# A change to a kernel

A Trainium2 kernel in raw Bass. Each change is traced through the code before it is run; then its result is given, and at the end why.

## The inputs

From the reference program:

~~~python
kernel_name = 'mk_seq_postln_d2_jaxref_r8_ff1b58'
~~~

The reference program's inputs, by name, type and shape:

~~~text
L0_attn_x: float32 [2, 512, 512]
L0_attn_wq: float32 [512, 4096]
L0_attn_wk: float32 [512, 1024]
L0_attn_wv: float32 [512, 1024]
L0_attn_wo: float32 [4096, 512]
L0_ffn_w1: float32 [1792, 512]
L0_ffn_mean_w1: float32 [1792, 512]
L0_ffn_w2: float32 [512, 1792]
L0_ffn_mean_w2: float32 [512, 1792]
L0_ffn_w3: float32 [1792, 512]
L0_ffn_mean_w3: float32 [1792, 512]
L1_attn_Wq: float32 [512, 512]
L1_attn_Wk: float32 [128, 512]
L1_attn_Wv: float32 [128, 512]
L1_attn_Wo: float32 [512, 512]
L1_ffn_Wg: float32 [1376, 512]
L1_ffn_Wu: float32 [1376, 512]
L1_ffn_Wd: float32 [512, 1376]
L1_ffn_ag: float32 [1376]
L1_ffn_au: float32 [1376]
L1_ffn_ad: float32 [512]
~~~

## The kernel

This version passes the check below. Parts that the changes do not touch are left out, as marked.

~~~python
import math
from contextlib import ExitStack
import numpy as np
import concourse.bass as bass
from concourse import mybir
F32 = mybir.dt.float32
F32R = mybir.dt.float32r
ALU = mybir.AluOpType
ACT = mybir.ActivationFunctionType
AX = mybir.AxisListType
P = 128
D = 512
DC = D // P
BATCH, SEQ = 2, 512
TOK = BATCH * SEQ
TT = TOK // P
QT = SEQ // P
# ... lines 18 to 21 left out
KVH1, G1, HD1 = 8, 4, 16
# ... lines 23 to 43 left out
def build_kernel(nc, x, attn0_w, ffn0_w, mean_w, attn1_w, ffn1_w, ad_rows, quant, consts, rope0, rope1, out):
    ctx = ExitStack()
    with ctx:
# ... lines 47 to 56 left out
        AR1 = ctx.enter_context(nc.sbuf_tensor("AR1", [P, 10240], F32R))
        BF = ctx.enter_context(nc.sbuf_tensor("BF", [P, 15360], F32))
        PS = ctx.enter_context(nc.psum_tensor("PS", [P, 8, 512], F32))
        scr = nc.dram_tensor("rope_scratch", (BATCH, 5, 2, P, SEQ), F32, kind="Internal").ap()
        def f32(view):
            return view.bitcast(F32)
# ... lines 63 to 105 left out
        V = AR[:, 20480:22528].rearrange("p (r s j k) -> p r s j k", r=2, s=2, j=QT)
# ... lines 107 to 120 left out
        kst = AR1[:, 0:4096].rearrange("p (h k) -> p h k", h=KVH1)
        OT1 = AR1[:, 4096:5120].rearrange("p (s h k) -> p s h k", s=2, h=4)
        ident_r, mask_r = AR1[:, 5120:5248], AR1[:, 5248:5376]
# ... lines 124 to 126 left out
        Vz = BF[:, 8192:12800].rearrange("p (j k) -> p j k", j=QT)
# ... lines 128 to 136 left out
        st = {n: small[:, 16 * k:16 * k + 16] for k, n in enumerate(names16)}
# ... lines 138 to 175 left out
        def turn_pe(pe, k):
            for t in range(TT):
                pe.wait_ge(T["fed"], TT * k + t + 1)
                wait(pe, T["low"], TT * k + t - 1 if t >= 2 else TT * k)
# ... lines 180 to 182 left out
            pe.wait_ge(T["low"], TT * (k + 1))
# ... lines 184 to 189 left out
        def turn_dve(dve, k, t):
            dve.wait_ge(T["high"], TT * k + t + 1)
            nc.vector.tensor_tensor(xT[:, 1, :, t * P:(t + 1) * P],
                                    PS[:, t % 2, :].rearrange("p (c k) -> p c k", c=DC),
                                    f32(xT[:, 0, :, t * P:(t + 1) * P]), ALU.subtract).then_inc(T["low"], 1)
# ... lines 195 to 225 left out
        T = names("turn", "fed", "turned", "high", "low")
        N = names("norm", "stats", "aggr", "var", "sqrt")
        A0 = names("a0", "raw_qkv", "raw_wo", "wq_hi", "wq_lo", "wk_hi", "wk_lo", "wv_hi", "wv_lo", "wo_hi", "wo_lo",
                   "scores", "masked", "maxed", "negmax", "exp", "rinv", "pnorm", "turned", "pt_hi", "pt_lo", "pv",
                   "o_hi", "o_lo", "yproj", "yadd", "vproj", "vcopy", "vturned", "v_hi", "v_lo",
                   "mean_in0", "mean_in1", "mean_d", "mean_abs", "mean_sum", "coeff_ps", "coeff")
        R0 = names("r0", "proj", "swap", "cos", "sin", "rot", "hi", "lo")
        NU = BATCH * QT
        def head_item(h):
            return 0 if h == 0 else h + 1
        def w_piece(kind, h, layer1=False):
            if layer1:
                src, dst = w_piece(kind, h)
                return src, W1["q"][:, :, h] if kind == "q" else W1[kind]
# ... lines 240 to 246 left out
        def split_hi(act, A, kind, g, h=0):
            src, dst = w_piece(kind, h, A is not A0)
            wait(act, A["raw_wo"] if kind == "o" else A["raw_qkv"], 16 * (g + 1))
            if A is A0:
# ... lines 251 to 254 left out
                elif kind == "v":
                    wait(act, A0["vproj"], 2 * g)
                else:
                    wait(act, A0["yproj"], NU * g)
            nc.scalar.activation(dst[:, 0], src, ACT.Copy).then_inc(A[f"w{kind}_hi"], 1)
        def split_lo(pool, A, kind, g, h=0):
            src, dst = w_piece(kind, h, A is not A0)
            pool.wait_ge(A[f"w{kind}_hi"], (4 * g + h if kind == "q" else g) + 1)
            nc.gpsimd.tensor_tensor(dst[:, 1], src, f32(dst[:, 0]), ALU.subtract).then_inc(A[f"w{kind}_lo"], 1)
        PIECES = {0: [("q", 0, 1), ("k", 0, 1)], 1: [("o", 0, 0)], 2: [("q", 1, 1), ("v", 0, 1)],
                  3: [("q", 2, 1)], 4: [("q", 3, 1)]}
        def upcoming(g, u, last_group):
            b, j = u // QT, (u + 1) % QT
# ... lines 268 to 280 left out
        def rope_act1(act, r, src, slot):
            act.wait_ge(R0["proj"], r + 1)
            wait(act, R0["rot"], r - 1)
            nc.scalar.activation(qs[0:64, slot, :], src[64:128, :], ACT.Copy)
            nc.scalar.activation(qs[64:128, slot, :], src[0:64, :], ACT.Copy).then_inc(R0["swap"], 1)
# ... lines 286 to 309 left out
        def pe_v(pe, g, bb, b, r):
# ... lines 311 to 313 left out
            mm3(PS[:, 7, :], lambda a, c: Wv[:, a, c, :], lambda m, c: xT[:, m, c, b * SEQ:(b + 1) * SEQ], DC)\
                .then_inc(A0["vproj"], 1)
        def pe_vturn(pe, bb):
            pe.wait_ge(A0["vcopy"], bb + 1)
            for j in range(QT):
                last = nc.tensor.transpose(PS[:, 7, j * P:(j + 1) * P], vtmp[:, j * P:(j + 1) * P], ident)
            last.then_inc(A0["vturned"], 1)
        def pe_attn0(pe):
            def body(g, first, last_group):
                for u in range(NU):
                    b, i = u // QT, u % QT
# ... lines 325 to 334 left out
                    if not (first and u == 0):
                        turn_p(n - 1, (u - 1) % QT)
# ... lines 337 to 341 left out
                    if not (first and u == 0):
                        pv(n - 1, (u - 1) % QT, ((u - 1) // QT) % 2)
# ... lines 344 to 381 left out
            turn_p(n - 1, QT - 1)
            oproj(n - 2, KVH0 - 1)
            pv(n - 1, QT - 1, 1)
# ... lines 385 to 387 left out
        def act_attn0(act):
# ... lines 389 to 391 left out
            def vcopy(bb):
                act.wait_ge(A0["vproj"], bb + 1)
                nc.scalar.activation(vtmp, PS[:, 7, :], ACT.Copy).then_inc(A0["vcopy"], 1)
            def v_hi(bb, b):
                act.wait_ge(A0["vturned"], bb + 1)
                nc.scalar.activation(V[:, b, 0], PS[:, 7, :].rearrange("p (j k) -> p j k", j=QT), ACT.Copy)\
# ... lines 398 to 426 left out
            def body(g, first, last_group):
                for u in range(NU):
                    b, i = u // QT, u % QT
                    n = NU * g + u
                    tb, nb, ng, j, has_next = upcoming(g, u, last_group)
                    if not (first and u == 0):
                        pt_hi(n - 1, (u - 1) % QT)
# ... lines 434 to 462 left out
            pt_hi(n - 1, QT - 1)
            o_hi(n - 1)
        def pool_attn0(pool):
# ... lines 466 to 495 left out
            def body(g, first, last_group):
                for u in range(NU):
                    b, i = u // QT, u % QT
# ... lines 499 to 515 left out
        def dve_attn0(dve):
# ... lines 517 to 530 left out
            def v_lo(bb, b):
                dve.wait_ge(A0["v_hi"], bb + 1)
                nc.vector.tensor_tensor(V[:, b, 1], PS[:, 7, :].rearrange("p (j k) -> p j k", j=QT),
# ... lines 534 to 557 left out
            def body(g, first, last_group):
                for u in range(NU):
                    b, i = u // QT, u % QT
# ... lines 561 to 569 left out
                    src = PS[:, 0:2, :].rearrange("p a (h k) -> p (a h) k", h=2)[:, :, k0 * P:256]
                    nc.vector.tensor_tensor(Sm[:, u % 2, :, k0 * P:256], src,
                                            mask0[:, k0 * P:256].unsqueeze(1).to_broadcast([P, G0, (2 - k0) * P]),
                                            ALU.add).then_inc(A0["masked"], 1)
                    if not (first and u == 0):
                        pt_lo(n - 1, (u - 1) % QT)
# ... lines 576 to 602 left out
            pt_lo(n - 1, QT - 1)
# ... lines 604 to 728 left out
                ffn_w13_hi(act, F, j, s)
            def w2_hi(j, s):
                wait(act, F["down"], TT * (j - 1))
                nc.scalar.activation(W2[:, s, 0], raww[:, s, 0, 1024:1536], ACT.Copy).then_inc(F["w2_hi"], 1)
            def silu(j, b, tile_scale):
                act.wait_ge(F["gate"], 2 * j + b + 1)
                wait(act, F["h"], 2 * (j - 1) + b + 1)
                nc.scalar.activation(sg[:, b], PS[:, 2 * b, :], ACT.Silu, scale=tile_scale).then_inc(F["silu"], 1)
            def h_hi(j, s, b):
                act.wait_ge(F["h"], 2 * j + b + 1)
                wait(act, F["down"], TT * (j - 1))
                nc.scalar.activation(hT[:, s, 0, b * SEQ:(b + 1) * SEQ], hh[:, b], ACT.Copy).then_inc(F["h_hi"], 1)
            if not diff:
                w13_hi(0, 0)
            def body(j, s, first, last=False):
                w2_hi(j, s)
                sc = 1.0 if diff else scale_g[:, s]
                silu(j, 0, sc)
                if not last:
                    sign(j + 1, 1 - s)
                h_hi(j, s, 0)
                silu(j, 1, sc)
                if not last:
                    w13_hi(j + 1, 1 - s)
                h_hi(j, s, 1)
            tiles(act, nt - 1, body)
            body(nt - 1, (nt - 1) % 2, False, True)
        def dve_ffn(dve, F, nt, diff, k):
            def combine(j, s):
                if diff:
                    ffn_combine(dve, F, j, s)
            def h(j, s, b):
                dve.wait_ge(F["silu"], 2 * j + b + 1)
                wait(dve, F["h_lo"], 2 * (j - 1) + b + 1)
                if diff:
                    ins = nc.vector.tensor_tensor(hh[:, b], PS[:, 2 * b + 1, :], sg[:, b], ALU.mult)
                else:
                    ins = nc.vector.scalar_tensor_tensor(hh[:, b], PS[:, 2 * b + 1, :], scale_u[:, s],
                                                         sg[:, b], ALU.mult, ALU.mult)
                ins.then_inc(F["h"], 1)
            def yadd(j, t):
                dve.wait_ge(F["down"], TT * j + t + 1)
                nc.vector.tensor_tensor(y[:, t, :], PS[:, 4 + t % 4, :], y[:, t, :], ALU.add).then_inc(F["yadd"], 1)
            def body(j, s, first, last=False):
                h(j, s, 0)
                if not last:
                    combine(j + 1, 1 - s)
                h(j, s, 1)
                if not first:
                    for t in range(TT):
                        yadd(j - 1, t)
            tiles(dve, nt - 1, body)
            body(nt - 1, (nt - 1) % 2, False, True)
            for t in range(TT):
                yadd(nt - 1, t)
                if t >= 1:
                    norm_stats(dve, k, t - 1, t - 1, F["yadd"], TT * (nt - 1) + t)
            norm_stats(dve, k, TT - 1, TT - 1, F["yadd"], TT * nt)
        def pe_ffn(pe, F, nt):
            def gate(j, s, b):
                pe.wait_ge(F["w13_lo"], j + 1)
                wait(pe, F["h"], 2 * (j - 1) + b + 1)
                for m in range(2):
                    last = mm3(PS[:, 2 * b + m, :], lambda a, c: W13[:, s, a, m, c, :],
                               lambda q, c: xT[:, q, c, b * SEQ:(b + 1) * SEQ], DC)
                last.then_inc(F["gate"], 1)
            def down(j, s):
                pe.wait_ge(F["w2_lo"], j + 1)
                pe.wait_ge(F["h_lo"], 2 * j + 2)
                for t in range(TT):
                    wait(pe, F["yadd"], TT * j + t - 3)
                    mm3(PS[:, 4 + t % 4, :], lambda a, c: hT[:, s, a, t * P:(t + 1) * P],
                        lambda q, c: W2[:, s, q, :], 1).then_inc(F["down"], 1)
            def body(j, s, first):
                gate(j, s, 0)
                gate(j, s, 1)
                if not first:
                    down(j - 1, 1 - s)
# ... lines 807 to 813 stand in the diff
        NI = 5 * BATCH
        NB = 2 * TT
        TILES1 = [0, 1, 2, 3, 5, 6, 7, 4]
        def tile_of(x):
            n = x // 2
            i = TILES1[n] % QT if x < NB else 0
            return n, i, x % 2, (i + 1) * P
        def before(x):
            return sum(1 for v in range(x) if tile_of(v)[1] > 0)
        def stat_keys(i):
            return P * min(i, 2)
        def scored(x, h):
# ... lines 826 to 833 stand in the diff
            assert NT0 % 2 == 0 and WO0 == 2 * FCOLS
            sp.wait_ge(F0["w2_lo"], NT0 - 1)
            sp.dma_start(raw[:, 0:WO0], attn1_w[:, 0:WO0]).then_inc(A1["raw_qkv"], 16)
            sp.wait_ge(F0["yadd"], TT * NT0)
            sp.dma_start(raw[:, WO0:WCOLS], attn1_w[:, WO0:WCOLS]).then_inc(A1["raw_wo"], 16)
            sp.dma_start(AF[:, rope1_at:rope1_at + 1024], rope1).then_inc(A1["tables"], 16)
            sp.dma_start(ztab, quant[:, 0:6]).then_inc(A1["mask"], 16)
            sp.dma_start(at_tau, quant[:, 8:24]).then_inc(A1["mask"], 16)
            sp.dma_start(at_gap, quant[:, 24:40]).then_inc(A1["mask"], 16)
            sp.dma_start(bigs, consts[:, 896:1536]).then_inc(A1["mask"], 16)
            sp.dma_start(mask0[:, 0:P], consts[:, 768:896]).then_inc(A1["mask"], 16)
            for r in range(NI):
                b, j = r // 5, r % 5
                sp.wait_ge(R1["lo"], r + 1)
                for s in range(2):
                    sp.dma_start(scr[b, j, s], f32(rq[:, r % 2, s, :])).then_inc(A1[f"stored{r % 2}"], 16)
            sp.wait_ge(A1["v"], TT)
            for s in range(2):
                sp.wait_ge(A1[f"stored{s}"], 16 * NI)
            for x in range(NB):
                n, i, hf, W = tile_of(x)
# ... lines 855 to 874 stand in the diff
                if j < 4:
                    pe.wait_ge(A1["wq_lo"], j + 1)
                else:
                    pe.wait_ge(A1["wk_lo"], 1)
                wait(pe, R1["cos"], r - 1)
                w = W1["q"][:, :, j] if j < 4 else W1["k"]
                mm3(PS[:, 6 + r % 2, :], lambda a, c: w[:, a, c, :], lambda m, c: xT[:, m, c, b * SEQ:(b + 1) * SEQ],
                    DC).then_inc(R1["proj"], 1)
                t = r - 2
                if t < 0:
                    continue
                pe.wait_ge(A1["wv_lo"], 1)
                wait(pe, A1["v"], t - 1)
                mm3(PS[:, 4 + t % 2, 0:P], lambda a, c: xT[:, a, c, t * P:(t + 1) * P],
                    lambda m, c: W1["v"][:, m, c, :], DC).then_inc(A1["vproj"], 1)
            pe.wait_ge(A1["mask_r"], 6)
            def slot(k):
                wait(pe, A1["ring_free"], k - 3)
# ... lines 893 to 900 stand in the diff
                    for h in two:
                        nc.tensor.matmul(slot(scored(x, h))[:, 0:W], qst[x % 3][0:48, h, :],
                                         kst[0:48, 4 * hf + h // G1, 0:W], start=True, stop=False)
                    for h in two:
                        nc.tensor.matmul(slot(scored(x, h))[:, W - P:W], ident_r, mask_r, start=False, stop=True)\
                            .then_inc(A1["ring_full"], 1)
            def lists(x, h):
                n, i, hf, W = tile_of(x)
                q, k = qst[x % 3][:, h, :], kst[:, 4 * hf + h // G1, 0:W]
                mark = above[:, h % 3, 0:W]
                if h % 8 == 0:
                    pe.wait_ge(A1["kneg"], 2 * (n // QT) + hf + 1)
                over = slot(listed(x, h, 1))
                nc.tensor.matmul(over[:, 0:W], ident_b, less_big[:, 0:W], start=True, stop=False)
                pe.wait_ge(A1["above"], 16 * before(x) + h + 1)
                nc.tensor.matmul(over[:, 0:W], big_b, mark, start=False, stop=False)
                under = slot(listed(x, h, 0))
                nc.tensor.matmul(under[:, 0:W], negbig_b, mark, start=True, stop=False)
                nc.tensor.matmul(under[:, W - P:W], ident_r, mask_r, start=False, stop=False)
                nc.tensor.matmul(under[:, 0:W], q[0:48], k[0:48], start=False, stop=True).then_inc(A1["ring_full"], 1)
                nc.tensor.matmul(over[:, 0:W], q[64:112], k[64:112], start=False, stop=True).then_inc(A1["ring_full"], 1)
            def values(x, q):
                n, i, hf, W = tile_of(x)
                pe.wait_ge(A1["pnorm"], 4 * x + q + 1)
                for kb in range(i + 1):
                    tn = tcount(x, q, kb)
                    wait(pe, A1["pt"], tn - 1)
                    for h in range(G1):
                        last = nc.tensor.transpose(PS[:, 4 + tn % 2, h * P:(h + 1) * P],
                                                   P1[:, q % 2, h, kb * P:(kb + 1) * P], ident)
                    last.then_inc(A1["turned"], 1)
                    if kb >= 1:
                        product(x, q, kb - 1)
                product(x, q, i)
            def product(x, q, kb):
                n, i, hf, W = tile_of(x)
                tn = tcount(x, q, kb)
                kv = 4 * hf + q
                pe.wait_ge(A1["pt"], tn + 1)
                if kv == 0 and kb == 0:
                    pe.wait_ge(A1["vz"], n // QT + 1)
                    wait(pe, A1["o_lo"], n)
                nc.tensor.matmul(PS[:, 6, :], Vz[:, kb, kv * P:(kv + 1) * P], PT1[:, tn % 2, :],
                                 start=(kv == 0 and kb == 0), stop=(kv == KVH1 - 1 and kb == i))\
                    .then_inc(A1["pv"], 1)
            def project(n):
                pe.wait_ge(A1["wo_lo"], 1)
                pe.wait_ge(A1["o_lo"], n + 1)
                wait(pe, A1["yadd"], n)
                mm3(PS[:, 7, :], lambda a, c: OT1[:, a, c, :], lambda m, c: W1["o"][:, m, c, :], G1)\
                    .then_inc(A1["yproj"], 1)
            for x in range(-1, NB + 2):
                xp = x - 1
                for h in range(16):
                    if 0 <= xp < NB and tile_of(xp)[1] > 0:
                        lists(xp, h)
                    if h == 11 and xp >= 1 and (xp - 1) % 2:
                        project((xp - 1) // 2)
                if x + 1 < NB:
                    scores(x + 1, 0)
                if 0 <= xp < NB and tile_of(xp)[1] > 0:
                    pe.wait_ge(A1["cut"], before(xp) + 1)
                    nc.tensor.matmul(PS[:, 7, 0:1], ones, flag_row, start=True, stop=True)\
                        .then_inc(A1["flag_ps"], 1)
                for q in range(4):
                    if x + 1 < NB and q < 3:
                        scores(x + 1, q + 1)
                    if 0 <= xp < NB:
                        values(xp, q)
        def act_weights1(act):
            act.wait_ge(F0["gate"], 2 * NT0)
            for h in range(4):
                split_hi(act, A1, "q", 0, h)
            act.wait_ge(F0["down"], TT * NT0)
            for k in ("k", "v"):
                split_hi(act, A1, k, 0)
        def act_attn1(act):
            split_hi(act, A1, "o", 0)
            def swap(r):
                src = PS[:, 6 + r % 2, :]
                act.wait_ge(R1["proj"], r + 1)
                wait(act, R1["rot"], r - 1)
                nc.scalar.activation(qs[0:64, r % 2, :], src[64:128, :], ACT.Copy)
                nc.scalar.activation(qs[64:128, r % 2, :], src[0:64, :], ACT.Copy).then_inc(R1["swap"], 1)
            swap(0)
            for r in range(NI):
# ... lines 987 to 994 left out
                act.wait_ge(A1["vproj"], t + 1)
                nc.scalar.activation(Vc[:, t, :], PS[:, 4 + t % 2, 0:P], ACT.Copy).then_inc(A1["v"], 1)
            act.wait_ge(A1["vproj"], TT)
            act.wait_ge(A1["mask"], 80)
            nc.scalar.activation(ident_r, ident, ACT.Copy).then_inc(A1["mask_r"], 1)
            nc.scalar.activation(mask_r, mask0[:, 0:P], ACT.Copy).then_inc(A1["mask_r"], 1)
            nc.scalar.activation(ident_b, ident, ACT.Copy).then_inc(A1["mask_r"], 1)
            nc.scalar.activation(less_big, bigs[:, 0:SEQ], ACT.Copy).then_inc(A1["mask_r"], 1)
            nc.scalar.activation(big_b, bigs[:, SEQ:SEQ + P], ACT.Copy).then_inc(A1["mask_r"], 1)
            nc.scalar.activation(negbig_b, bigs[:, SEQ:SEQ + P], ACT.Copy, scale=-1.0).then_inc(A1["mask_r"], 1)
            def count(x, r):
                n, i, hf, W = tile_of(x)
                act.wait_ge(A1["thr"], ROUNDS * before(x) + r + 1)
                first = 16 * ((ROUNDS - 1) * before(x) + r)
                for h in range(16):
                    wait(act, A1["acc"], first + h - 1)
                    nc.scalar.activation(junk[h % 2][:, 0:W], S1[x % 2][:, h, 0:W], ACT.Sign,
                                         bias=st["nthr"][:, x % 2, h:h + 1],
                                         accum_out=acc[:, ACC_OF[r], h:h + 1]).then_inc(A1["acc"], 1)
            def exp(x, q):
                n, i, hf, W = tile_of(x)
                act.wait_ge(A1["nmax"], x + 1)
                un = 4 * x + q
                if un >= 2:
                    xx, qq = (x, q - 2) if q >= 2 else (x - 1, q + 2)
                    act.wait_ge(A1["turned"], tcount(xx, qq, tile_of(xx)[1]) + 1)
                for h in range(G1):
                    hd = 4 * q + h
                    kw = {} if i > 0 else {"accum_out": rsum1[:, hd:hd + 1]}
                    last = nc.scalar.activation(P1[:, q % 2, h, 0:W], S1[x % 2][:, hd, 0:W], ACT.Exp,
                                                bias=st["nmax"][:, x % 2, hd:hd + 1], scale=SCALE1, **kw)
                last.then_inc(A1["exp"], 1)
            def pt(x, q):
                for kb in range(tile_of(x)[1] + 1):
                    tn = tcount(x, q, kb)
                    act.wait_ge(A1["turned"], tn + 1)
                    wait(act, A1["pv"], tn - 1)
                    nc.scalar.activation(PT1[:, tn % 2, :], PS[:, 4 + tn % 2, :], ACT.Copy).then_inc(A1["pt"], 1)
            for x in range(0, NB + 2):
                xp = x - 1
                search, shown = x < NB and tile_of(x)[1] > 0, 0 <= xp < NB
                if search:
                    count(x, 0)
                if x >= 3 and x % 2:
                    n = (x - 3) // 2
                    act.wait_ge(A1["pv"], tcount(x - 1, 0, 0))
                    wait(act, A1["yproj"], n)
                    nc.scalar.activation(OT1[:, 0], PS[:, 6, :].rearrange("p (h k) -> p h k", h=4), ACT.Copy)\
                        .then_inc(A1["o_hi"], 1)
                if shown:
                    exp(xp, 0)
                if search:
                    count(x, 1)
                if shown:
                    exp(xp, 1)
                if search:
                    count(x, 2)
                if shown:
                    act.wait_ge(A1["tau"], xp + 1)
                    pt(xp, 0)
                    exp(xp, 2)
                    pt(xp, 1)
                    exp(xp, 3)
                    pt(xp, 2)
                    pt(xp, 3)
        def pool_attn1(pool):
            for h in range(4):
                split_lo(pool, A1, "q", 0, h)
            for k in ("k", "v", "o"):
                split_lo(pool, A1, k, 0)
            pool.wait_ge(A1["tables"], 16)
            for r in range(NI):
                pool.wait_ge(R1["swap"], r + 1)
                nc.gpsimd.tensor_tensor(qs[:, r % 2, :], qs[:, r % 2, :], stab, ALU.mult).then_inc(R1["sin"], 1)
            def norm(x, q):
                n, i, hf, W = tile_of(x)
                pool.wait_ge(A1["rinv"], 4 * x + q + 1)
                sl = P1[:, q % 2, :, 0:W]
                nc.gpsimd.tensor_tensor(sl, sl, rinv1[:, 4 * q:4 * q + 4].unsqueeze(2).to_broadcast([P, G1, W]),
# ... lines 1074 to 1080 stand in the diff
            negate(0, 1)
            for x in range(NB):
                for q in range(4):
                    norm(x, q)
                if x in (2 * QT - 2, 2 * QT - 1):
                    pool.wait_ge(A1["pnorm"], 4 * x + 4)
                    negate(1, x % 2)
        def dve_attn1(dve):
            v = nc.vector
            nc.vector.memset(Vz, 0.0).then_inc(A1["tiny"], 1)
            dve.wait_ge(A1["tables"], 16)
            def cos(r):
                dve.wait_ge(R1["swap"], r + 1)
                wait(dve, R1["rot"], r)
                v.tensor_tensor(tcos, PS[:, 6 + r % 2, :], ctab, ALU.mult).then_inc(R1["cos"], 1)
            cos(0)
            for r in range(NI):
                dve.wait_ge(R1["sin"], r + 1)
                dve.wait_ge(R1["cos"], r + 1)
                wait(dve, R1["hi"], r)
                wait(dve, R1["lo"], r)
                v.tensor_tensor(rot, tcos, qs[:, r % 2, :], ALU.add).then_inc(R1["rot"], 1)
                if r + 1 < NI:
                    cos(r + 1)
                dve.wait_ge(R1["hi"], r + 1)
                v.tensor_tensor(rq[:, r % 2, 1, :], rot, f32(rq[:, r % 2, 0, :]), ALU.subtract)\
                    .then_inc(R1["lo"], 1)
            dve.wait_ge(A1["v"], TT)
            dve.wait_ge(A1["wo_lo"], 1)
            dve.wait_ge(A1["mask"], 80)
            dve.wait_ge(A1["mask_r"], 6)
            for s in range(2):
                dve.wait_ge(A1[f"stored{s}"], 16 * NI)
            v.memset(gap, 1.0).then_inc(A1["tiny"], 1)
            tiny = [2]
            def step(ins):
                ins.then_inc(A1["tiny"], 1)
                tiny[0] += 1
                dve.wait_ge(A1["tiny"], tiny[0])
            def evac(x, q):
                n, i, hf, W = tile_of(x)
                if x >= 2:
                    dve.wait_ge(A1["exp"], 4 * (x - 2) + q + 1)
                    if tile_of(x - 2)[1] > 0:
                        dve.wait_ge(A1["final"], 4 * before(x - 2) + q + 1)
                for h in range(4 * q, 4 * q + 4):
                    k = scored(x, h)
                    dve.wait_ge(A1["ring_full"], k + 1)
                    v.tensor_scalar(S1[x % 2][:, h, 0:W], PS[:, k % 4, 0:W], 0.0, TAKEN, ALU.add, ALU.max,
                                    accum_out=st["rmax"][:, x % 2, h:h + 1]).then_inc(A1["ring_free"], 1)
                if i > 0:
                    for h in range(4 * q, 4 * q + 4):
                        dve.wait_ge(A1["ring_free"], scored(x, h) + 1)
                        v.bn_stats(stat6[:, h, :], S1[x % 2][:, h, 0:stat_keys(i)]).then_inc(A1["stat"], 1)
            def start(x):
                n, i, hf, W = tile_of(x)
                dve.wait_ge(A1["ring_free"], scored(x, 15) + 1)
                v.tensor_scalar(st["nmax"][:, x % 2], st["rmax"][:, x % 2], -SCALE1, None, ALU.mult)\
                    .then_inc(A1["nmax"], 1)
                if i == 0:
                    return
                N = stat_keys(i)
                dve.wait_ge(A1["stat"], 16 * before(x) + 16)
                me, mo, ve, vo = (stat6[:, :, k] for k in (1, 4, 2, 5))
                step(v.tensor_tensor(st["msum"], me, mo, ALU.add))
                step(v.tensor_tensor(st["mdiff"], me, mo, ALU.subtract))
                step(v.tensor_tensor(st["mdiff"], st["mdiff"], st["mdiff"], ALU.mult))
                step(v.tensor_tensor(st["vsum"], ve, vo, ALU.add))
                step(v.scalar_tensor_tensor(st["vsum"], st["mdiff"], N / 4.0, st["vsum"], ALU.mult, ALU.add))
                step(v.scalar_tensor_tensor(st["spread"], st["msum"], -0.5, st["rmax"][:, x % 2], ALU.mult, ALU.add))
                step(v.tensor_scalar(st["spread"], st["spread"], 0.36, 1e-30, ALU.mult, ALU.max))
                step(v.reciprocal(st["scaled"], st["spread"]))
                step(v.scalar_tensor_tensor(st["vsum"], st["vsum"], 1.0 / N, st["scaled"], ALU.mult, ALU.mult))
                step(v.tensor_tensor(st["spread"], st["spread"], st["vsum"], ALU.add))
                step(v.tensor_scalar(st["step"], st["spread"], ztab[:, i - 1:i], None, ALU.mult))
                step(v.tensor_scalar(st["nslope"], st["spread"], ztab[:, 2 + i:3 + i], None, ALU.mult))
                v.scalar_tensor_tensor(st["nthr"][:, x % 2], st["msum"], -0.5, st["step"], ALU.mult, ALU.add)\
                    .then_inc(A1["thr"], 1)
            def update(x, r):
                n, i, hf, W = tile_of(x)
# ... lines 1161 to 1182 left out
            def mark(x, h):
                n, i, hf, W = tile_of(x)
# ... lines 1185 to 1188 left out
            def pick(x, h):
                W = tile_of(x)[3]
                for side in range(2):
                    k = listed(x, h, side)
                    dve.wait_ge(A1["ring_full"], k + 1)
                    v.max(best[:, h, SIDE * side:SIDE * side + SIDE], PS[:, k % 4, 0:W]).then_inc(A1["ring_free"], 1)
            def cut(x):
                n, i, hf, W = tile_of(x)
                missing, below, over = st["square"], st["err"], st["scaled"]
                rows = missing.unsqueeze(2).to_broadcast([P, 16, 16])
                dve.wait_ge(A1["above"], 16 * (before(x) + 1))
                step(v.tensor_scalar(missing, acc[:, 2], -1.0, float(TOPK), ALU.mult, ALU.add))
                step(v.tensor_tensor(hit, at_tau.unsqueeze(1).to_broadcast([P, 16, 16]), rows, ALU.is_equal))
                dve.wait_ge(A1["ring_free"], listed(x, 15, 1) + 1)
                step(v.tensor_tensor(val, hit, best, ALU.mult))
                step(v.tensor_reduce(below, val[:, :, 0:SIDE], AX.X, ALU.add))
                step(v.tensor_reduce(over, val[:, :, SIDE:2 * SIDE], AX.X, ALU.add))
                step(v.tensor_tensor(st["tau"][:, x % 2], below, over, ALU.subtract))
                step(v.tensor_tensor(gap[:, :, 0:WINDOW], best[:, :, 0:WINDOW], best[:, :, 1:WINDOW + 1], ALU.is_gt))
                step(v.tensor_tensor(hit, at_gap.unsqueeze(1).to_broadcast([P, 16, 16]), rows, ALU.is_equal))
                step(v.tensor_tensor(val, hit, gap, ALU.mult))
                v.tensor_reduce(flag_row, val.rearrange("p h s -> p (h s)"), AX.X, ALU.add).then_inc(A1["cut"], 1)
            def resolve(x):
                n, i, hf, W = tile_of(x)
                dve.wait_ge(A1["flag_ps"], before(x) + 1)
                step(v.tensor_copy(flag_int, PS[0:1, 7, 0:1]))
                good = dve.value_load(flag_int)
                with dve.If(good != RESOLVED):
                    dve.wait_ge(A1["exp"], 4 * x + 2)
                    for h in range(16):
                        row, wk = S1[x % 2][:, h, 0:W], work[:, 0:W]
                        v.tensor_copy(wk, row)
                        dve.drain()
                        with dve.Fori(0, TOPK // 8):
                            v.max(best[:, h, 0:8], wk)
                            dve.drain()
                            v.match_replace(wk, best[:, h, 0:8], wk, TAKEN)
                            dve.drain()
                        v.tensor_scalar(wk, wk, TAKEN, DROPPED, ALU.not_equal, ALU.mult)
                        dve.drain()
                        v.tensor_tensor(row, row, wk, ALU.add)
                        dve.drain()
                    v.memset(st["tau"][:, x % 2], -1.0e38)
                    dve.drain()
                v.tensor_copy(flag_row, flag_row).then_inc(A1["tau"], 1)
            def final(x, q):
                n, i, hf, W = tile_of(x)
                dve.wait_ge(A1["exp"], 4 * x + q + 1)
                if i > 0:
                    for h in range(4 * q, 4 * q + 4):
                        pr = P1[:, q % 2, h % 4, 0:W]
                        last = v.scalar_tensor_tensor(pr, S1[x % 2][:, h, 0:W], st["tau"][:, x % 2, h:h + 1], pr,
                                                      ALU.is_ge, ALU.mult, accum_out=rsum1[:, h:h + 1])
                    last.then_inc(A1["final"], 1)
                    dve.wait_ge(A1["final"], 4 * before(x) + q + 1)
                v.reciprocal(rinv1[:, 4 * q:4 * q + 4], rsum1[:, 4 * q:4 * q + 4]).then_inc(A1["rinv"], 1)
            for x in range(-1, NB + 2):
                xp = x - 1
                topk = 0 <= xp < NB and tile_of(xp)[1] > 0
                done = (x - 3) // 2 if x >= 3 and x % 2 else -1
                search = 0 <= x < NB and tile_of(x)[1] > 0
                if topk:
                    mark(xp, 0)
                    mark(xp, 1)
                for h in range(16):
                    if topk:
                        if h + 2 < 16:
                            mark(xp, h + 2)
                        pick(xp, h)
                    if search and h in (6, 14):
                        update(x, (h - 6) // 8)
                    if done >= 0 and h == 7:
                        dve.wait_ge(A1["o_hi"], done + 1)
                        v.tensor_tensor(OT1[:, 1], PS[:, 6, :].rearrange("p (h k) -> p h k", h=4), f32(OT1[:, 0]),
                                        ALU.subtract).then_inc(A1["o_lo"], 1)
                    if done >= 0 and h == 15:
                        dve.wait_ge(A1["yproj"], done + 1)
                        t = TILES1[done]
                        v.tensor_tensor(y[:, t, :], PS[:, 7, :], y[:, t, :], ALU.add).then_inc(A1["yadd"], 1)
                        norm_stats(dve, 3, done, t, A1["yadd"], done + 1)
                if topk:
                    cut(xp)
                if 0 <= xp < NB and xp % (2 * QT) == 0:
                    b = xp // (2 * QT)
                    if b > 0:
                        dve.wait_ge(A1["pv"], tcount(xp, 0, 0))
                    dve.wait_ge(A1["tiny"], 1)
# ... lines 1276 to 1281 stand in the diff
                    v.memset(st["tau"][:, xp % 2], 0.0).then_inc(A1["tau"], 1)
# ... lines 1283 to 1294 stand in the diff
        def _(sp):
            for t in range(TT):
                sp.dma_start(y[:, t, :], x[t * P:(t + 1) * P, :]).then_inc(s_x, 16)
            sp.dma_start(ident, consts[:, 0:128]).then_inc(s_const, 16)
            sp.dma_start(mask0, consts[:, 128:384]).then_inc(s_const, 16)
            sp.dma_start(AF[:, base + WCOLS:base + WCOLS + 1024], rope0).then_inc(s_const, 16)
            sp_attn0(sp)
            def free0(sp, slot):
                assert 2 * FCOLS <= WCOLS
                if slot == 0:
                    for k, count in (("q", G0), ("k", 1), ("v", 1), ("o", 1)):
                        sp.wait_ge(A0[f"w{k}_lo"], count * KVH0)
                else:
                    sp.wait_ge(A0["mean_abs"], 6 * KVH0)
                    sp.wait_ge(A0["yadd"], NU * KVH0)
            sp_ffn(sp, F0, NT0, ffn0_w, True, free0)
            sp_attn1(sp)
            def free1(sp, slot):
                if slot == 1:
                    return
                sp.wait_ge(A1["yadd"], TT)
                sp.dma_start(adrow, ad_rows).then_inc(F1["ad"], 16)
            sp_ffn(sp, F1, NT1, ffn1_w, False, free1)
            for t in range(TT):
                sp.wait_ge(T["fed"], TT * 4 + t + 1)
                sp.dma_start(out[t * P:(t + 1) * P, :], y[:, t, :]).then_inc(s_out, 16)
            sp.wait_ge(s_out, 16 * TT)
        @block.tensor
        def _(pe):
            pe.wait_ge(s_const, 16 * CONST_DMAS)
            turn_pe(pe, 0)
            pe.wait_ge(s_ready, 1)
            pe_attn0(pe)
            turn_pe(pe, 1)
            pe_ffn(pe, F0, NT0)
            turn_pe(pe, 2)
            pe_attn1(pe)
            turn_pe(pe, 3)
            pe_ffn(pe, F1, NT1)
        @block.scalar
        def _(act):
            turn_act(act, 0)
            act_attn0(act)
            ffn_sign(act, F0, 0, 0)
            norm_act(act, 1)
            ffn_w13_hi(act, F0, 0, 0)
            turn_act(act, 1)
            act_ffn(act, F0, NT0, True)
            act_weights1(act)
            norm_act(act, 2)
            turn_act(act, 2)
            act_attn1(act)
            norm_act(act, 3)
            turn_act(act, 3)
            act.wait_ge(F1["ad"], 16)
            act_ffn(act, F1, NT1, False)
            norm_act(act, 4)
        @block.gpsimd
        def _(pool):
            pool_attn0(pool)
            pool_ffn(pool, F0, NT0, True)
            pool_attn1(pool)
            pool.wait_ge(F1["ad"], 16)
            pool_ffn(pool, F1, NT1, False)
        @block.vector
        def _(dve):
            nc.vector.memset(ones, 1.0).then_inc(s_ready, 1)
            for t in range(TT):
                dve.wait_ge(s_x, 16 * TT)
                nc.vector.tensor_copy(nwt[:, 0:1], y[:, t, 0:1]).then_inc(T["fed"], 1)
                dve.wait_ge(T["fed"], t + 1)
            for t in range(TT):
                turn_dve(dve, 0, t)
            dve_attn0(dve)
            def first_weights():
                dve.wait_ge(A0["coeff"], 1)
                ffn_combine(dve, F0, 0, 0)
            norm_dve(dve, 1, meanwhile=first_weights)
# ... lines 1373 to 1379 left out
def _constants():
# ... lines 1381 to 1394 left out
    f1 = (np.float32(1.0) / np.float32(10000.0) ** (np.arange(0, HD1, 2, dtype=np.float32) / np.float32(HD1)))
# ... lines 1396 to 1404 left out
def _quantiles():
    q = np.arange(P)[:, None] + P * np.arange(1, QT)[None, :] + 1.0
# ... lines 1407 to 1416 left out
def _layout(i):
# ... lines 1418 to 1434 left out
    def heads_last(w, n):
        return w.reshape(n // 8, 8, HD1, D).transpose(0, 2, 1, 3).reshape(n // 8 * P, D)
# ... lines 1437 to 1439 left out
    o1 = a("L1_attn_Wo").T.reshape(KVH1, G1, HD1, D).transpose(0, 2, 1, 3).reshape(P, G1 * D)
# ... lines 1441 to 1461 left out
~~~

## The check

Each version is built for the chip and then run in the instruction-level simulator with its race detector on. The run must end, and the outputs must be finite and agree with the reference within bounds. A version can fail by a data race, a semaphore race, a deadlock, NaN or inf, wrong values, a read of memory that it has not written, or a refusal by the build. The simulator fills memory that was never written with NaN and refuses most reads of bytes that still belong to an earlier tile.

## Change 1, to the kernel above

~~~diff
--- before.py
+++ after.py
@@ -807,7 +807,8 @@
             tiles(pe, nt, body)
             down(nt - 1, (nt - 1) % 2)
         A1 = names("a1", "raw_qkv", "raw_wo", "wq_hi", "wq_lo", "wk_hi", "wk_lo", "wv_hi", "wv_lo", "wo_hi", "wo_lo",
-                   "tables", "vproj", "v", "vz", "stored0", "stored1", "kst0", "kst1", "qst0", "qst1", "qst2", "mask", "mask_r",
+                   "tables", "vproj", "v", "vz", "stored0", "stored1", "kst00", "kst01", "kst02", "kst03",
+                   "kst10", "kst11", "kst12", "kst13", "qst0", "qst1", "qst2", "mask", "mask_r",
                    "ring_full", "ring_free", "kneg", "above", "tiny", "stat", "nmax", "thr", "acc", "cut", "tau",
                    "flag_ps", "exp", "final", "rinv", "pnorm", "turned", "pt", "pv", "o_hi", "o_lo", "yproj", "yadd")
         R1 = names("r1", "proj", "swap", "cos", "sin", "rot", "hi", "lo")
@@ -826,8 +827,8 @@
             return 16 * x + 32 * before(x - 1) + h
         def listed(x, h, side):
             return 16 * min(x + 2, NB) + 32 * before(x) + 2 * h + side
-        def keys_read(x):
-            return (listed(x, 15, 1) if tile_of(x)[1] > 0 else scored(x, 15)) + 1
+        def keys_read(x, h=15):
+            return (listed(x, h, 1) if tile_of(x)[1] > 0 else scored(x, h)) + 1
         def tcount(x, q, kb):
             return sum(4 * (tile_of(v)[1] + 1) for v in range(x)) + q * (tile_of(x)[1] + 1) + kb
         def sp_attn1(sp):
@@ -855,20 +856,21 @@
                 b = n // QT
                 if x >= 3:
                     sp.wait_ge(A1["ring_full"], keys_read(x - 3))
-                if n % QT == 0:
-                    if x >= 2:
-                        sp.wait_ge(A1["ring_full"], keys_read(x - 2))
-                    for low in (0, 64):
-                        for a, s in enumerate((0, 1, 0)):
-                            src = scr[b, 4, s].rearrange("(c h) t -> c h t", c=HD1)
-                            sp.dma_start(f32(kst[low + a * HD1:low + (a + 1) * HD1, 4 * hf:4 * hf + 4]),
-                                         src[:, 4 * hf:4 * hf + 4]).then_inc(A1[f"kst{hf}"], 16)
                 for low in (0, 64):
                     for j in range(2):
                         for a, s in enumerate((0, 0, 1)):
                             src = scr[b, 2 * hf + j, s].rearrange("(c h) t -> c h t", c=HD1)
                             sp.dma_start(f32(qst[x % 3][low + a * HD1:low + (a + 1) * HD1, 8 * j:8 * j + 8]),
                                          src[:, :, i * P:(i + 1) * P]).then_inc(A1[f"qst{x % 3}"], 16)
+                if n % QT == 0:
+                    for g in range(4):
+                        if x >= 2:
+                            sp.wait_ge(A1["ring_full"], keys_read(x - 2, G1 * g + G1 - 1))
+                        for low in (0, 64):
+                            for a, s in enumerate((0, 1, 0)):
+                                src = scr[b, 4, s].rearrange("(c h) t -> c h t", c=HD1)
+                                sp.dma_start(f32(kst[low + a * HD1:low + (a + 1) * HD1, 4 * hf + g]),
+                                             src[:, 4 * hf + g]).then_inc(A1[f"kst{hf}{g}"], 16)
         def pe_attn1(pe):
             for r in range(NI):
                 b, j = r // 5, r % 5
@@ -893,8 +895,8 @@
                 return PS[:, k % 4]
             def scores(x, q):
                 n, i, hf, W = tile_of(x)
+                pe.wait_ge(A1[f"kst{hf}{q}"], 96 * (n // QT + 1))
                 if q == 0:
-                    pe.wait_ge(A1[f"kst{hf}"], 96 * (n // QT + 1))
                     pe.wait_ge(A1[f"qst{x % 3}"], 16 * 12 * (x // 3 + 1))
                 for pair in range(2 * q, 2 * q + 2):
                     two = (2 * pair, 2 * pair + 1)
@@ -1074,7 +1076,8 @@
                                         ALU.mult).then_inc(A1["pnorm"], 1)
             def negate(b, hf):
                 k = kst[64:112, 4 * hf:4 * hf + 4]
-                pool.wait_ge(A1[f"kst{hf}"], 96 * (b + 1))
+                for g in range(4):
+                    pool.wait_ge(A1[f"kst{hf}{g}"], 96 * (b + 1))
                 nc.gpsimd.tensor_scalar(k, f32(k), -1.0, None, ALU.mult).then_inc(A1["kneg"], 1)
                 pool.wait_ge(A1["kneg"], 2 * b + hf + 1)
             negate(0, 0)
@@ -1276,6 +1279,8 @@
                     dst = Vz.rearrange("p j (v c) -> p j v c", c=P + HD1)[:, :, :, 0:HD1]
                     src = Vc[:, b * QT:(b + 1) * QT, :].rearrange("p j (v c) -> p j v c", c=HD1)
                     v.tensor_copy(dst, src).then_inc(A1["vz"], 1)
+                if x + 1 < NB:
+                    evac(x + 1, 0)
                 if topk:
                     resolve(xp)
                 elif 0 <= xp < NB:
@@ -1283,12 +1288,12 @@
                 for q in range(4):
                     if 0 <= xp < NB:
                         final(xp, q)
-                    if x + 1 < NB:
-                        evac(x + 1, q)
-                    if search and q == 2:
+                    if x + 1 < NB and q < 3:
+                        evac(x + 1, q + 1)
+                    if search and q == 1:
                         update(x, 2)
-                if x + 1 < NB:
-                    start(x + 1)
+                    if x + 1 < NB and q == 2:
+                        start(x + 1)
         CONST_DMAS = 3
         block = ctx.enter_context(nc.Block())
         @block.sync
~~~

### Trace

1. The diff, hunk by hunk.
 - A1 names: `kst0`, `kst1` become `kst00..kst03`, `kst10..kst13`, six more semaphores.
 - `keys_read(x, h=15)`: takes a head.
 - `sp_attn1`: the `qst` loads precede the `kst` loads; `kst` loads become one set of 6 DMAs per `4 * hf + g`, each set behind its own `ring_full` wait if `x >= 2`.
 - `scores`: waits on `kst{hf}{q}` in every q.
 - `negate`: waits on four semaphores.
 - DVE loop: `evac(x + 1, 0)` is moved ahead of `resolve(xp)`; the q loop now runs `evac(x + 1, q + 1)`; `update(x, 2)` moves to q == 1, `start(x + 1)` to q == 2. It touches S1, rmax, nmax and the PSUM ring banks 0 to 3.

2. Semaphore space. A1 had 47 names and now has 53. A0 has 37, R0 and R1 8 each, T 5, N 4. F0 and F1 names are not printed, but the growth is six against the 256 on the core, of which some are reserved. Nothing points at a shortage.

3. New DMA shapes and counts. `kst[low + a*16 : low + (a+1)*16, 4*hf+g]` is [16, 512]. `src[:, 4*hf+g]` of "(c h) t -> c h t" with c=16 is [16, 512]. Two lows times three pieces gives 6 DMAs, 96 increments, matching `96 * (n // QT + 1)`. The bytes written over all g are those of the old four-head DMA.

4. Is a key group overwritten while PE still reads it? Reloads occur at x=8 (n=4, hf=0) and x=9. At x=8, g=0, SP waits `keys_read(6, 3)`; tile 6 has i=3, so this is `listed(6,3,1)+1`. In `lists`, the `under` product reads `k[0:48]` and the `over` product reads `k[64:112]`, and the latter carries side 1. The Trainium skill's tensor engine page says matmuls complete in program order, so both reads, and the earlier `scores(6, 0)`, are finished. Tile 7 uses hf=1. The group is free.

5. Can the 96-count waits be met by wrong increments? `scores(6,q)` waits 96 on `kst0q`; the second round starts only after `lists(6)` of that group, which follows that wait on PE. Pool's first `negate` is ordered by `kneg`, which `lists` waits on at h=0. The second `negate` waits 192 on all four. Its partitions 64 to 112 are disjoint from the 0 to 48 read by `scores`. This is consistent.

6. Does the qst-first order harm? The wait `keys_read(x - 3)` still precedes the qst writes, and the slot is x % 3. It holds.

7. DVE order after the change, in iteration x with xp = x-1: picks, `cut(xp)`, the Vz copy when due, `evac(x+1,0)`, `resolve(xp)`, `final(xp,0)`, `evac(x+1,1)`, `final(xp,1)`, `evac(x+1,2)`, `update(x,2)`, `final(xp,2)`, `evac(x+1,3)`, `start(x+1)`, `final(xp,3)`. Before, `final(xp,q)` came ahead of `evac(x+1,q)` for every q; now each evac comes one final earlier.

8. What does `evac(x+1, q)` wait for? With its argument X = x+1 and X-2 = xp, it has `dve.wait_ge(A1["exp"], 4 * (x - 2) + q + 1)`, that is `exp >= 4*xp+q+1`. If `tile_of(x - 2)[1] > 0` it also has `dve.wait_ge(A1["final"], 4 * before(x - 2) + q + 1)`, that is `final >= 4*before(xp)+q+1`. The body of `evac` is not in the diff.

9. First trips. x=-1: evac(0,0..3) have no waits on exp; start(0) follows. x=0: evac(1,·), the same. x=1, xp=0, i=0: evac(2,0) needs exp >= 1. ACT's exp(0,0) needs nmax >= 1 from start(0), which is done. Tile 0 has i=0, so there is no `final` wait, and final(0,q) does not read S1. evac(2,1) needs exp >= 2, whose un=1 has no turned wait. evac(2,2) needs exp(0,2), which needs tau, memset already, and the turn of q=0, fed by final(0,0)'s `rinv`, which is earlier on DVE. evac(2,3) needs exp(0,3), fed by final(0,1). All are reachable. start(2) comes after evac(2,3), so nmax slot 0 is no longer being read by exp(0,·).

10. x=2, xp=1, i=0: evac(3,0) needs exp >= 5. ACT has count(2,0) first, with thr from start(2), then exp(1,0). exp(1,1) sits after count(2,1), whose thr should come from update(2,0) at h=6, and exp(1,2) after count(2,2), from update(2,1) at h=14; both precede the evacs on DVE. The body of `update` is left out. Nothing printed blocks here.

11. x=3, xp=2. `tile_of(2)`: n=1, TILES1[1]=1, so i=1 and `before(2)`=0. DVE marks, picks, cuts, then reaches evac(4,0). Its wait on exp >= 9 can be met by exp(2,0). Its second wait is `final >= 4*0 + 0 + 1 = 1`. Who increments `final`? Only `last.then_inc(A1["final"], 1)` inside `final(x, q)` under `if i > 0`. Tiles 0 and 1 had i=0 and gave nothing, so the value is 0. The next increment belongs to final(2,0), which stands behind evac(4,0) and resolve(2) on the same vector queue.

12. Could another engine supply that count? The printed increments of `final` are DVE's alone, and the ACT, Pool and PE parts of layer 1 do not name it; the few lines of these parts left out concern rope. The vector stream is in order, so it stops at this wait. ACT then stalls on tau >= 3 before pt(2,0), PE on `flag_ps` and values stages, and SP on ring counts. The cycle closes on every schedule.

13. Would data also be at risk? evac(4,0) would overwrite S1[0] heads 0 to 3, which final(2,0) and resolve(2) still need. The wait prevents the overwrite from ever happening, so no race or wrong value precedes the stop.

14. Weighing: the key split holds up. The moved evac waits for an increment from an instruction behind it on its own queue, at tile 2, with certainty. The forecast is a hang.

Verdict before the run: it deadlocks (chance of passing: 2 in 100).

### Result

The version deadlocked.

~~~text
DeadlockException: Deadlock detected!
simulate(): machine quiescent with 33 timeline(s) still parked — deadlock:
  core 0 I-11696: parked on SemWait { wait: SyncWait { sync_type: semaphore, id: 233, ant_name: Some("a1_rinv"), wait_mode: sem_ge_imm, wait_value: Some(9), wait_reg: None }, receive_overhead_ns: 35 }
  core 0 I-13626: parked on SemWait { wait: SyncWait { sync_type: semaphore, id: 232, ant_name: Some("a1_final"), wait_mode: sem_ge_imm, wait_value: Some(1), wait_reg: None }, receive_overhead_ns: 11 }
  core 0 I-368: parked on SemWait { wait: SyncWait { sync_type: semaphore, id: 219, ant_name: Some("a1_ring_full"), wait_mode: sem_ge_imm, wait_value: Some(144), wait_reg: None }, receive_overhead_ns: 0 }
[cut]
~~~

## Trying a fix

Step 11 found this fault: `a1_final` >= 1 is the vector queue's wait in `evac(4,0)`, ahead of `final(2,0)`. `a1_rinv` >= 9 is Pool in `norm(2,0)`; `a1_ring_full` >= 144 is SP's `keys_read(3)`. Each `evac(x + 1, q)` must follow `final(xp, q)`, and `start` must follow all four. The message is cut.

~~~diff
--- before.py
+++ after.py
@@ -1280,6 +1280,4 @@
                     src = Vc[:, b * QT:(b + 1) * QT, :].rearrange("p j (v c) -> p j v c", c=HD1)
                     v.tensor_copy(dst, src).then_inc(A1["vz"], 1)
-                if x + 1 < NB:
-                    evac(x + 1, 0)
                 if topk:
                     resolve(xp)
@@ -1289,9 +1287,9 @@
                     if 0 <= xp < NB:
                         final(xp, q)
-                    if x + 1 < NB and q < 3:
-                        evac(x + 1, q + 1)
+                    if x + 1 < NB:
+                        evac(x + 1, q)
                     if search and q == 1:
                         update(x, 2)
-                    if x + 1 < NB and q == 2:
+                    if x + 1 < NB and q == 3:
                         start(x + 1)
         CONST_DMAS = 3
~~~

Every `final` count that `evac` needs is now issued earlier on the vector queue, and `start` again follows all evacuations. The split key loads and the earlier `update(x, 2)` stay. That update likely waits for `count(x, 2)`, which ACT runs before its `tau` wait, so it should not block at q == 1. Its left-out body is the main risk, with the six added semaphores and the reloads at x=8 and 9 next. Chance of passing: 88 in 100.

The patched version passed the check.

The run confirms that removing the cycle ends the deadlock, in the simulator, not on a chip. The patch cures the fault and keeps the split key loads and `update(x, 2)` at q == 1, whose left-out body the forecast guessed at. It gives up the earlier `evac` and `start`. "`start` again follows all evacuations" misleads: in the failing version it already stood after `evac(x + 1, 3)`. No run tested a hunk alone.

## Why change 1 failed

A wait can never be met when its missing increment stands behind it on the same in-order queue. The program order gives this; the Trainium skill's PSUM page calls the VectorE queue strict FIFO, so a chip would hang as well. Before the change, `final(xp, q)` stood ahead of `evac(x + 1, q)` in every trip. The wait itself is right, since it guards S1, which the two share.

The trace in hindsight. The forecast was right; steps 8 and 11 decided it.
- Step 2, "A1 had 47 names and now has 53": 46 and 52.
- Step 2, "R0 and R1 8 each, T 5": 7 each and 4.
- Step 12, "PE on `flag_ps` and values stages": PE increments `flag_ps`. It likely parks before `values(2, 0)`, in `scores(4, 1)`, where slot 100 needs `ring_free` 97 and DVE has given 96.

Step 10 rested on the left-out body of `update`, step 12 partly on a guess about left-out lines.

The patched version keeps the per-group `kst` loads and semaphores, so its pass settles the doubts of steps 2 to 6 in the simulator.

To carry over. When a call with waits is moved earlier on an in-order engine queue, evaluate each wait in every trip in which it is active, beginning with the first, and check that no required increment depends, directly or through another engine's wait, on an instruction now behind it on that queue.
